# A change to a kernel

A Trainium2 kernel in raw Bass. Each change is traced through the code before it is run; then its result is given, and at the end why.

## The inputs

From the reference program:

~~~python
kernel_name = 'mk_hybrid_d1_jaxref_r8_9e6b59'
~~~

The reference program's inputs, by name, type and shape:

~~~text
L0_attn_a_x: float32 [8, 256, 256]
L0_attn_a_w_qkv: float32 [256, 768]
L0_attn_a_w_out: float32 [256, 256]
L0_attn_a_q_gain: float32 [16]
L0_attn_b_key: float32 [2, 256, 256]
L0_attn_b_value: float32 [2, 256, 256]
L0_attn_b_Wqkv: float32 [768, 256]
L0_attn_b_Wproj: float32 [256, 256]
L0_attn_b_bproj: float32 [256]
L0_ffn_router_w: float32 [256, 64]
L0_ffn_router_bias: float32 [64]
L0_ffn_wg: float32 [64, 256, 64]
L0_ffn_wu: float32 [64, 256, 64]
L0_ffn_wd: float32 [64, 64, 256]
L0_ffn_swg: float32 [2, 256, 256]
L0_ffn_swu: float32 [2, 256, 256]
L0_ffn_swd: float32 [2, 256, 256]
~~~

## The kernel

This version passes the check below. Parts that the changes do not touch are left out, as marked.

~~~python
from contextlib import ExitStack
import numpy as np
import concourse.bass as bass
from concourse import mybir
F32 = mybir.dt.float32
BF16 = mybir.dt.bfloat16
I32 = mybir.dt.int32
U32 = mybir.dt.uint32
ALU = mybir.AluOpType
ACT = mybir.ActivationFunctionType
AX = mybir.AxisListType
P = 128
B, S, D = 8, 256, 256
# ... lines 14 to 18 left out
H, HD = 16, 16
# ... lines 20 to 24 left out
KR = len(TERMS) * HD
# ... lines 26 to 35 left out
EARLY = 6
class Signal:
    def __init__(self, sem, per_run):
        self.sem, self.per_run = sem, per_run
# ... lines 40 to 53 left out
def build(nc, t):
    with ExitStack() as ctx:
# ... lines 56 to 59 left out
        X = sb("X", [P, NT, D])
# ... lines 61 to 76 left out
        hot = sb("hot", [P, H])
# ... lines 78 to 85 left out
        weights = [sb(f"weights{r}", [P, 2048]) for r in range(2)]
        wqk = [w[:, 0:1024].rearrange("p (c n) -> p c n", c=KC) for w in weights]
        wv = [w[:, 1024:1536].rearrange("p (c n) -> p c n", c=KC) for w in weights]
        wo = [w[:, 1536:2048].rearrange("p (c n) -> p c n", c=KC) for w in weights]
# ... lines 90 to 103 left out
        v_all = big[:, 0:NT * D].rearrange("p (i h d) -> p i h d", i=NT, h=H)
# ... lines 105 to 107 left out
        arena = sb("arena", [P, 12288])
        qs = [arena[:, 4096 * i:4096 * i + 2048].bitcast(BF16).rearrange("p (h n) -> p h n", h=H) for i in range(3)]
        ks = [arena[:, 4096 * i + 2048:4096 * i + 4096].bitcast(BF16).rearrange("p (h n) -> p h n", h=H) for i in range(3)]
        cload = arena[:, 0:5 * P]
        gu_slot = [arena[:, 2048 * i:2048 * i + 2048] for i in range(4)] + [weights[0][:, :]]
        down_slot = [arena[:, 8192 + 1024 * i:9216 + 1024 * i] for i in range(4)] + [tables[:, :]]
        fixed_gu = [gu_slot[i // GROUP][:, 512 * (i % GROUP):512 * (i % GROUP) + 512].rearrange("p (t n) -> p t n", t=2) for i in range(FRING)]
        fixed_d = [down_slot[i // GROUP][:, 256 * (i % GROUP):256 * (i % GROUP) + 256] for i in range(FRING)]
        spill = sb("spill", [P, 3072])
        over_gu = [spill[:, 512 * i:512 * i + 512].rearrange("p (t n) -> p t n", t=2) for i in range(RING)]
        over_d = [spill[:, 2048 + 256 * i:2304 + 256 * i] for i in range(RING)]
        xpair = [big[:, 512 * i:512 * i + 512].rearrange("p (t d) -> p t d", t=2) for i in range(XRING)]
        gring = [spill[:, D * i:D * (i + 1)] for i in range(12)] + [tables[:, D * i:D * (i + 1)] for i in range(GRING - 12)]
        tmp = sb("tmp", [P, 8800])
        qr = [tmp[:, 0:1024], tmp[:, 1024:2048]]
        sq = tmp[:, 2048:3072]
        nrm = tmp[:, 3072:3328]
        rinv = tmp[:, 3328:3584]
        qf = [tmp[:, 3584:4608], tmp[:, 4608:5632]]
# ... lines 127 to 132 stand in the diff
        yrow = tmp[:, 7680:8192]
        yt = tmp[:, 8192:8704]
        ytb = [arena[:, 1024 + 512 * i:1536 + 512 * i] for i in range(2)]
        mx = tmp[:, 8704:8736].rearrange("p (t h) -> p t h", h=H)
        hide = sb("hide", [P, 2 * P], BF16)
        masked = sb("masked", [P, 2, 3 * P], BF16)
        rs = tmp[:, 8752:8760]
        rem = tmp[:, 8760:8776]
        nmx = [sb(f"nmx{i}", [P, GT])[:, :] for i in range(2)]
        place_prod = spill[:, 0:1024]
        lb = spill[:, 0:256]
        pairk = spill[:, 256:512].bitcast(BF16).rearrange("p (a n) -> p a n", a=GT)
        slotmap = spill[:, 1024:1280].rearrange("p (i e) -> p i e", i=GT)
        far = spill[:, 1280:1536].rearrange("p (i e) -> p i e", i=GT)
        old_at, new_at, moved, grown, limit = (spill[:, 1536 + 64 * k:1600 + 64 * k] for k in range(5))
        tiles = [spill[:, 1856:1920], spill[:, 1920:1984]]
        cmp = spill[:, 1984:2048]
        ends = [spill[:, 2048:2112], spill[:, 2112:2176]]
        msk = [spill[:, 2176 + 128 * i:2304 + 128 * i].bitcast(BF16) for i in range(2)]
# ... lines 152 to 179 left out
        ps = [ctx.enter_context(nc.psum_tensor(f"ps{i}", [P, 512], F32)) for i in range(8)]
# ... lines 181 to 192 left out
        p1_ready, res_ready, p2_ready, p3_ready = (signal(n, 8) for n in ("p1_ready", "res_ready", "p2_ready", "p3_ready"))
        parts_stored = [signal(f"parts_stored{i}", 16 * 8 * B // 2) for i in range(2)]
        stack_in = [signal(f"stack_in{i}", 16 * len(TERMS) * 2 * (3 if i < 2 else 2)) for i in range(3)]
        vb_ready, vpad = signal("vb_ready", 8), signal("vpad", 1)
        s1_done, mx_ready, mT_done = signal("s1_done", 128), signal("mx_ready", 128), signal("mT_done", 16)
        hi_ready, rem_ready, mid_ready, lo_ready = (signal(n, 16) for n in ("hi_ready", "rem_ready", "mid_ready", "lo_ready"))
        hide_ready = signal("hide_ready")
        neg_out, neg_spread = signal("neg_out", 16), signal("neg_spread", 16)
# ... lines 201 to 214 left out
        sd_done, sx_added = signal("sd_done", 8), signal("sx_added", 8)
# ... lines 216 to 247 left out
        pauses = [0]
        block = ctx.enter_context(nc.Block())
        barriers = {}
        def barrier(e, name):
            barriers[name] = barriers.get(name, 0) + 1
            e.drain().then_inc(phase_end.sem, 1)
            e.wait_ge(phase_end.sem, 3 * barriers[name])
        def down_bank(j, half):
            return ps[4 + j % 2 * 2 + half]
        def over_pair(m):
            return m // 2 + m % 2 * (FIXED // 2)
        def rows_of(table, s):
            first_row = (s // 2 if s % 2 == 0 else FIXED + over_pair(s // 2)) * 2 * P
            return table[first_row:first_row + 2 * P, :].rearrange("(t p) d -> p t d", p=P)
        def load_fixed(e, g):
            i, e0 = g % FSLOTS, 2 * GROUP * g
            gu = gu_slot[i].rearrange("p (e n) -> p e n", e=2 * GROUP)
            dn = down_slot[i].rearrange("p (m a n) -> p m a n", m=GROUP, a=2)
            e.dma_start(gu, t["we"][e0:e0 + 2 * GROUP, :, 0:4 * FF].rearrange("e p n -> p e n")).then_inc(fixed_in[i].sem, 16)
            down = t["we"][e0:e0 + 2 * GROUP, :, 4 * FF:].rearrange("(m t) (a f) n -> t a f m n", t=2, a=2)
# ... lines 268 to 274 stand in the diff
        def turn_bank(r, b):
            return ps[7] if b >= TB else ps[b if r == 0 else 2 + b]
        def rank_bank(r, g):
            return ps[6] if g else ps[1 if r == 0 else 4]
        @block.sync
        def _(sp):
            source = {name: dst for dst, name in CONSTS}
            def load_x(q):
                sp.dma_start(X[:, q * NT // 4:(q + 1) * NT // 4, :], x_tiles[:, q * NT // 4:(q + 1) * NT // 4, :]).then_inc(x_in[q].sem, 16)
            load_x(0)
            for name in FIRST:
                sp.dma_start(source[name], t[name]).then_inc(consts_in.sem, 16)
            load_x(1)
            for name in SECOND:
                sp.dma_start(source[name], t[name]).then_inc(heads_in.sem, 16)
            load_x(2)
            load_x(3)
            sp.dma_start(cload, t["cload"][:, 2048:]).then_inc(cload_in.sem, 16)
            for dst, name in CONSTS:
                if name not in FIRST + SECOND + ("cload",):
                    sp.dma_start(dst, t[name]).then_inc(later_in.sem, 16)
            def clear_tiles(b):
                n = NTILE // B
                sp.dma_start(xd.rearrange("(p a) d -> p a d", a=NTILE)[:, bass.ds(b * n, n), :],
                             zero[:, :].rearrange("p (a d) -> p a d", a=1).broadcast_to([P, n, D])).then_inc(zeroed.sem, 16)
            sp.wait_ge(setup_done.sem, 2)
            for r in range(2):
                def store_parts(b):
# ... lines 303 to 309 stand in the diff
                        for n, term in enumerate(TERMS):
                            src = parts[b].rearrange("s q n -> (s q) n").rearrange("(d k h) n -> k d h n", d=HD, h=H)[term[side] * 2 + side]
                            sp.dma_start(dst[HD * n:HD * n + HD, :, :], src).then_inc(stack_in[b % 3].sem, 16)
                sp.wait_ge(*hot_ready(r, 1))
                for i in range(1, 3):
                    sp.dma_start(ks[i][KR:KM, :, :], ks[0][KR:KM, :, :]).then_inc(hot_ready.sem, 16)
                for b in range(B):
                    store_parts(b)
                    if b == 2:
                        sp.wait_ge(cast_done.sem, 1)
# ... lines 320 to 328 stand in the diff
                    if r == 0:
                        clear_tiles(b)
                if r == 0:
                    clear_tiles(0)
                    clear_tiles(1)
                def load_over(m):
                    i = m % RING
                    pv = sp.value_load(te[0:1, over_pair(m):over_pair(m) + 1], min_val=0, max_val=EMPTY)
                    for half, ev in enumerate((pv & (E - 1), (pv >> 7) & (E - 1))):
                        w = t["we"][bass.ds(ev, 1)].rearrange("e p n -> (e p) n")
                        sp.dma_start(over_gu[i][:, half, :], w[:, 0:4 * FF], cond=(pv & 127) < E).then_inc(over_in[i].sem, 16)
                        sp.dma_start(over_d[i][FF * half:FF * half + FF].rearrange("f (a n) -> f a n", a=2),
                                     w[:, 4 * FF:].rearrange("(a f) n -> f a n", a=2), cond=(pv & 127) < E).then_inc(over_in[i].sem, 16)
                sp.wait_ge(*s2_done(r, B * H))
                if r == 1:
                    sp.wait_ge(op1_done.sem, B)
                if r == 0:
                    sp.wait_ge(op_done.sem, B)
                for g in range(FSLOTS):
                    load_fixed(sp, g)
                if r == 0:
                    for b in range(B):
                        n = NTILE // B
                        sp.dma_start(yd.rearrange("(p a) d -> p a d", a=NTILE)[64:, b * n:b * n + n, :],
                                     zero[64:, :].rearrange("p (a d) -> p a d", a=1).broadcast_to([64, n, D])).then_inc(y_zeroed.sem, 16)
                sp.wait_ge(*te_ready(r, 1))
                for m in range(RING):
                    load_over(m)
                for m in range(RING, FIXED):
                    sp.wait_ge(*ed_done(r, 2 * (m - RING) + 2))
                    load_over(m)
                    done = m - RING
                    if done % GROUP == GROUP - 1 and done + FRING < FIXED:
                        load_fixed(sp, (done + 1 + FRING) // GROUP - 1)
            for i in range(0, NT, TB):
                sp.wait_ge(*g_used(1, (i + TB) * K))
                sp.dma_start(out_tiles[:, i:i + TB, :], X[:, i:i + TB, :]).then_inc(stored.sem, 16)
            sp.wait_ge(stored.sem, 16 * NT // TB)
        @block.gpsimd
        def _(pool):
# ... lines 369 to 374 left out
            for r in range(2):
                def mark_heads(i):
                    pool.tensor_copy(ks[i][KR:KM, :, :], hot[KR:KM, :].rearrange("p (h o) -> p h o", o=1).broadcast_to([KM - KR, H, S])
# ... lines 378 to 393 left out
                pool.wait_ge(*p3_ready(r, B))
                for i in range(3):
                    pool.memset(vb[i][:, :, :, HD:HD + 1], 1.0)
                    pool.memset(vb[i][:, :, :, HD + 1:VW], 0.0).then_inc(vpad.sem, 1)
                pool.wait_ge(vpad.sem, 1 + 3 * (r + 1))
                def copy_v(b):
# ... lines 400 to 403 left out
                    pool.tensor_copy(vb[b % 3][:, :, :, 0:HD], v_all[:, b * TB:(b + 1) * TB, :, :]).then_inc(vb_ready.sem, 1)
# ... lines 405 to 409 left out
                def split_maxima(b, q):
# ... lines 411 to 415 left out
                    pool.wait_ge(*mx_ready(r, b * H + 8 * q + 8))
# ... lines 417 to 419 left out
                    pool.tensor_tensor(left, m, hi, ALU.subtract).then_inc(rem_ready.sem, 1)
# ... lines 421 to 423 left out
                    pool.tensor_tensor(lo, left, mid, ALU.subtract).then_inc(lo_ready.sem, 1)
                def normal_rows(b):
# ... lines 426 to 429 left out
                    for i in range(b * TB, b * TB + TB):
                        pool.tensor_scalar(xn_all[:, i, :], X[:, i, :], mv[:, i, 0:1], rstd[:, i:i + 1],
                                           ALU.subtract, ALU.mult).then_inc(rp_ready.sem, 1)
# ... lines 433 to 435 left out
                for s in range(B + 1):
# ... lines 437 to 451 left out
                    if s == 0:
                        for i in range(2):
                            pool.wait_ge(*parts_stored[i](r, 128 * B // 2))
# ... lines 455 to 508 left out
        def _(pe):
            pe.wait_ge(consts_in.sem, 16 * len(FIRST))
            def late_in(run, b, half):
                pe.wait_ge(*sg_ready(run, 2 * b + half))
                for w, bank in ((swg, ps[4]), (swu, ps[5])):
                    for j in range(2):
                        ch = half * 2 + j
                        for c in range(KC):
                            mm = pe.matmul(bank[:, j * S:(j + 1) * S], w[:, c, ch * P:(ch + 1) * P],
                                           xnt_all[:, c, b * S:b * S + S], start=(c == 0), stop=(c == KC - 1))
                mm.then_inc(gu_done.sem, 1)
            def late_out(run, b):
                pe.wait_ge(*sg_ready(run, 2 * b + 2))
                pe.wait_ge(*sx_added(run, b))
                for tt in range(TB):
                    for ch in range(SC):
                        mm = pe.matmul(ps[6][:, tt * D:(tt + 1) * D], late_g[(b - EARLY) % 2][:, ch, tt * P:(tt + 1) * P],
                                       swd[:, ch, :], start=(ch == 0), stop=(ch == SC - 1))
                mm.then_inc(sd_done.sem, 1)
            for r in range(2):
                if r == 1:
                    barrier(pe, "pe")
                def scores(b, h):
# ... lines 532 to 539 stand in the diff
                        mm = pe.matmul(bank[:, at:at + keys], qs[i][0:KR, h, tt * P:(tt + 1) * P],
                                       ks[i][0:KR, h, 0:keys], start=True, stop=True)
                    mm.then_inc(s1_done.sem, 1)
                def project_step(s, i, has):
                    if has[0]:
                        pe.wait_ge(*xn_ready(r, s * 2 + 2))
                        pe.wait_ge(*xt_ready(r, s))
                        for tt in range(TB):
                            for c in range(KC):
                                mm = pe.transpose(ps[0][:, c * S + tt * P:c * S + tt * P + P],
                                                  xn[:, tt, c * P:(c + 1) * P], ident[:, :])
                        mm.then_inc(xT_done.sem, 1)
                    if has[1] and r == 0:
                        if isinstance(s, int) and s == 1:
                            pe.wait_ge(heads_in.sem, 16 * len(SECOND))
                        pe.wait_ge(sq_ready.sem, s)
                        pe.wait_ge(nrm_ready.sem, s - 1)
                        for c in range(2 * KC):
                            mm = pe.matmul(ps[4][32 * c:32 * c + 32, 0:S], headsum[:, :], sq[:, c * S:(c + 1) * S],
                                           start=True, stop=True)
# ... lines 560 to 570 left out
                    if has[1] and r == 0:
# ... lines 572 to 577 left out
                        if isinstance(s, int) and s == B:
# ... lines 579 to 581 left out
                            scores(0, 0)
                            scores(0, 1)
# ... lines 584 to 588 left out
                                               wv[r][:, c, :], start=(c == 0), stop=(c == KC - 1))
                        mm.then_inc(v_done.sem, 1)
                    if has[1] and r == 0:
                        pe.wait_ge(qn_ready.sem, s * 3)
                        pe.wait_ge(rope_ready.sem, (s - 1) * 2)
                        for side in range(2):
                            mm = pe.matmul(ps[6][:, side * S:(side + 1) * S], rotm[:, :],
                                           qf[1 - i][:, side * 512:side * 512 + S], start=True, stop=True)
                        mm.then_inc(rot_done.sem, 1)
                if r == 0:
                    pipeline(pe, B, 2, 2, project_step)
                    pe.wait_ge(rope_ready.sem, 2 * B)
                    pe.wait_ge(nrm_ready.sem, B)
                else:
                    late_in(0, EARLY, 0)
                    late_in(0, EARLY, 1)
                    late_out(0, EARLY)
                    for b in range(B):
                        if b in (2, 3):
                            late_in(0, EARLY + 1, b - 2)
# ... lines 609 to 616 stand in the diff
                        pe.wait_ge(*neg_spread(r, b * 2 + h // 8 + 1))
                    if h == 0 and b < 3:
                        pe.wait_ge(*hot_ready(r, 1 if b == 0 else 33))
                    if b == 0 and h == 0:
                        pe.wait_ge(*v_out(r, B))
                    pe.wait_ge(*exp_ready(r, b * H + h - 1))
                    bank = ps[2 + h % 2]
                    for kb in range(TB):
                        q0 = kb * P if causal(r) else 0
                        mm = pe.matmul(bank[:, kb * S:kb * S + S - q0], ks[i][0:KM, h, kb * P:(kb + 1) * P],
                                       qs[i][0:KM, h, q0:S], start=True, stop=not causal(r))
                        if causal(r):
                            mm = pe.matmul(bank[:, kb * S:kb * S + P], identb, mask_t, start=False, stop=True)
                    mm.then_inc(s2_done.sem, 1)
                def weigh(b, g, kb):
                    if kb == 0:
                        if g == 0:
                            pe.wait_ge(*vb_ready(r, b + 1))
                        pe.wait_ge(*exp_ready(r, b * H + 4 * g + 4))
# ... lines 636 to 707 left out
                for s in range(B + 2):
                    first, second, third = s < B, 1 <= s <= B, s >= 2
                    for h in range(H + 1):
                        if first and h < H and s * H + h >= early_scores:
                            scores(s, h)
                        if second and h < H:
# ... lines 714 to 730 left out
                        if s == B and h == 0 and r == 0:
                            pe.wait_ge(*mx_ready(r, B * H))
# ... lines 733 to 763 left out
                def shared_in(s, half):
# ... lines 765 to 768 left out
                    for w, bank in ((swg, ps[half]), (swu, ps[2 + half])):
                        for j in range(2):
                            ch = half * 2 + j
                            for c in range(KC):
                                mm = pe.matmul(bank[:, j * S:(j + 1) * S], w[:, c, ch * P:(ch + 1) * P],
                                               xnt_all[:, c, s * S:s * S + S], start=(c == 0), stop=(c == KC - 1))
                    mm.then_inc(gu_done.sem, 1)
                def shared_out(s):
                    pe.wait_ge(*sg_ready(r, s * 2 + 2))
                    pe.wait_ge(*sx_added(r, s))
                    for tt in range(TB):
                        for ch in range(SC):
                            mm = pe.matmul(ps[4][:, tt * D:(tt + 1) * D], sg[s % 2][ch // 2][:, ch % 2, tt * P:(tt + 1) * P],
                                           swd[:, ch, :], start=(ch == 0), stop=(ch == SC - 1))
                    mm.then_inc(sd_done.sem, 1)
                def name_turn():
                    pe.wait_ge(*tef_ready(r, 1))
                    pe.transpose(ps[6][0:1, 3 * P:4 * P], tef, ident[:, :]).then_inc(teT_done.sem, 1)
                shared_in(0, 0)
                turn_normal(2)
                turn_normal(3)
                if r == 1:
                    ranks(0)
                logits(1)
                shared_in(0, 1)
                turn_normal(4)
# ... lines 795 to 820 stand in the diff
                    for tt in range(2):
                        for c in range(KC):
                            mm = pe.transpose(ps[s % 2][:, c * 2 * P + tt * P:c * 2 * P + tt * P + P],
                                              xpair[s % XRING][:, tt, c * P:(c + 1) * P], ident[:, :])
                    mm.then_inc(eT_done.sem, 1)
                def gate_up(j):
                    m = j // 2
                    if j % 2 == 0:
                        pe.wait_ge(*fixed_in[m // GROUP % FSLOTS](r, 80 * (m // FRING + 1)))
                        w = fixed_gu[m % FRING]
                    else:
                        pe.wait_ge(*over_in[m % RING](r, 64 * (m // RING + 1)))
                        w = over_gu[m % RING]
                    pe.wait_ge(*ext_ready(r, j + 1))
                    pe.wait_ge(*eh_ready(r, j - 1))
                    for part in range(2):
                        for c in range(KC):
                            for tt in range(2):
                                mm = pe.matmul(ps[2 + j % 2][FF * tt:FF * tt + FF, part * P:(part + 1) * P],
                                               w[:, tt, c * 2 * FF + part * FF:c * 2 * FF + part * FF + FF],
# ... lines 841 to 852 left out
                pe.wait_ge(*sg_ready(r, 2 * EARLY))
                for s in range(0, PAIRS + 4, 2):
# ... lines 855 to 857 left out
                    if s == 4:
                        pe.wait_ge(*sx_added(r, EARLY))
# ... lines 860 to 868 left out
                if r == 1:
                    barrier(pe, "pe")
                    for b in range(EARLY, B):
# ... lines 872 to 875 left out
        def _(act):
            def copy(dst, src):
                return act.activation(dst, src, ACT.Copy)
# ... lines 879 to 887 left out
            for r in range(2):
                if r == 1:
                    barrier(act, "act")
                def project_step(s, i, has):
                    if has[0]:
                        act.wait_ge(*xT_done(r, s + 1))
                        act.wait_ge(*v_done(r, s))
                        copy(xt[:, :, :].rearrange("p c n -> p (c n)"), ps[0][:, :]).then_inc(xt_ready.sem, 1)
                    if has[1]:
                        act.wait_ge(rinv_ready.sem, s - 1)
                        act.wait_ge(ss_done.sem, s)
                        act.activation(nrm, ps[4][:, 0:S], ACT.Sqrt, bias=epsu).then_inc(nrm_ready.sem, 1)
                    if has[2]:
                        act.wait_ge(qf_ready.sem, s - 1)
                        first_part(s - 2, i, qf[i])
                    for side in range(2):
                        if has[0]:
                            if side == 0:
                                act.wait_ge(qn_ready.sem, max((s - 1) * 3, 0) if isinstance(s, int) else (s - 1) * 3)
                            act.wait_ge(*qk_done(r, s * 2 + side + 1))
                            copy(qr[i][:, side * 512:(side + 1) * 512], ps[1 + side][:, :]).then_inc(qk_raw.sem, 1)
                        if has[2] and side == 0:
                            second_part(s - 2, i)
                    if has[0]:
                        act.wait_ge(*qk_raw(r, s * 2 + 2))
                        act.wait_ge(ss_done.sem, s)
                        act.activation(sq, qr[i], ACT.Square).then_inc(sq_ready.sem, 1)
                        act.wait_ge(*v_done(r, s + 1))
# ... lines 916 to 925 stand in the diff
                def normal_rows(b):
                    act.wait_ge(bve_ready.sem, b + 1)
                    act.activation(bsd[:, :], bve[:, :], ACT.Sqrt).then_inc(bsd_ready.sem, 1)
                    act.wait_ge(brstd_ready.sem, 2 * (b + 1))
                    act.wait_ge(*xT_done(r, b))
                    for tt in range(TB):
                        act.activation(xn[:, tt, :], X[:, b * TB + tt, :], ACT.Identity, bias=bshift[:, tt:tt + 1],
                                       scale=brstd[:, tt:tt + 1]).then_inc(xn_ready.sem, 1)
                def keep_x(b):
                    act.wait_ge(*xT_done(r, b + 1))
                    act.wait_ge(*v_done(r, b))
                    copy(xt[:, :, :].rearrange("p c n -> p (c n)"), ps[0][:, :]).then_inc(xt_ready.sem, 1)
                def keep_qk(b):
                    act.wait_ge(*res_ready(r, max(b - 1, 0)))
                    for side in range(2):
                        act.wait_ge(*qk_done(r, b * 2 + side + 1))
                        act.activation(qr[b % 2][:, side * 512:(side + 1) * 512], ps[1 + side][:, :], ACT.Copy,
                                       scale=HD ** -0.5 if side == 0 else 1.0).then_inc(qk_raw.sem, 1)
                    act.wait_ge(*qk_raw(r, b * 2 + 2))
                def keep_v(b):
                    act.wait_ge(*v_done(r, b + 1))
                    copy(v_all[:, b * TB:b * TB + TB, :, :].rearrange("p t h d -> p (t h d)"), ps[3][:, :]).then_inc(v_out.sem, 1)
# ... lines 948 to 950 left out
                else:
                    late_tanh(0, EARLY, 0)
                    mark_heads(0)
                    late_tanh(0, EARLY, 1)
                    normal_rows(0)
                    keep_x(0)
                    for b in range(B):
# ... lines 958 to 960 left out
                        first_part(b, b % 2, qr[b % 2])
# ... lines 962 to 964 left out
                        if b in (1, 2):
                            late_tanh(0, EARLY + 1, b - 1)
                        second_part(b, b % 2)
                def take_turned(b):
                    act.wait_ge(yT_done.sem, b + 1)
                    act.wait_ge(op_done.sem, b)
                    copy(yt, ps[6][:, :]).then_inc(yt_ready.sem, 1)
                def take_maxima(b, q):
                    act.wait_ge(*mT_done(r, b * 2 + q + 1))
                    act.wait_ge(*neg_spread(r, b * 2 + q - 1))
                    copy(negmax[KR:KM, q, :], ps[7][KR:KM, 0:S]).then_inc(neg_out.sem, 1)
                def take_group(b, g):
                    act.wait_ge(*pv_done(r, b * 4 + g + 1))
                    act.wait_ge(*oT_done(r, b * 4 + g - 1))
                    if b == 0 and g == 0:
                        act.wait_ge(*parts_stored[1](r, 128 * B // 2))
                    copy(ot[g % 2], ps[4][:, g % 2 * S:g % 2 * S + S]).then_inc(ot_ready.sem, 1)
                def exponent(b, h):
                    act.wait_ge(*s2_done(r, b * H + h + 1))
# ... lines 984 to 987 left out
                def keep_turned(b):
                    act.wait_ge(*rT_done(r, b + 1))
                    copy(xnt_all[:, :, b * S:b * S + S], turn_bank(r, b)[:, :].rearrange("p (c n) -> p c n", c=KC)).then_inc(xnt_ready.sem, 1)
                for s in range(B + 2):
                    first, second, third = s < B, 1 <= s <= B, s >= 2
                    for h in range(H):
# ... lines 994 to 1007 left out
                if r == 1:
                    for b in range(B):
                        act.wait_ge(yT1_done.sem, b + 1)
                        act.wait_ge(op1_done.sem, max(b - 1, 0))
                        copy(ytb[b % 2], ps[b % 2][:, :]).then_inc(yt1_ready.sem, 1)
# ... lines 1013 to 1040 left out
                for s in range(3, EARLY):
                    shared_tanh(s, 0)
                    shared_tanh(s, 1)
                def keep_rows(j):
                    act.wait_ge(*eT_done(r, j + 1))
                    act.wait_ge(*egu_done(r, j - 3))
                    copy(xdt[j % 4].rearrange("p c n -> p (c n)"), ps[j % 2][:, :]).then_inc(ext_ready.sem, 1)
                def first_results(j):
                    act.wait_ge(*ed_done(r, j + 1))
                    act.wait_ge(*y_out[j % YRING](r, 16 * (j // YRING)))
                    copy(ypair[j % YRING][:, 0, :], down_bank(j, 0)[:, 0:D]).then_inc(ya_ready.sem, 1)
# ... lines 1052 to 1071 left out
                if r == 1:
                    barrier(act, "act")
                    for b in range(EARLY, B):
# ... lines 1075 to 1077 left out
        def _(dve):
# ... lines 1079 to 1100 left out
            def normalise(b, done):
                for tt in range(TB):
                    at = bass.ds(b * TB + tt, 1)
                    dve.tensor_scalar(xn[:, tt, :], X[:, at, :].rearrange("p a d -> p (a d)"),
                                      mv[:, at, 0:1].rearrange("p a o -> p (a o)"), rstd[:, at],
                                      ALU.subtract, ALU.mult).then_inc(done.sem, 1)
# ... lines 1107 to 1120 left out
                for tt in range(TB):
                    dve.bn_stats(bstats[:, tt, :], X[:, bass.ds(b * TB + tt, 1), :].rearrange("p a d -> p (a d)")).then_inc(bstat_done.sem, 1)
                dve.wait_ge(bstat_done.sem, (b + 1) * TB)
                settle()
                for tt in range(TB):
                    dve.bn_aggr(bmv[:, tt, :], bstats[:, tt, :]).then_inc(baggr_done.sem, 1)
                dve.wait_ge(baggr_done.sem, (b + 1) * TB)
                settle()
                dve.wait_ge(bsd_ready.sem, b)
                dve.tensor_scalar(bve[:, :], bmv[:, :, 1], EPS_LN, None, ALU.add).then_inc(bve_ready.sem, 1)
            def batch_scale(b):
                dve.wait_ge(bsd_ready.sem, b + 1)
                dve.wait_ge(*xn_ready(1, b * TB))
                dve.reciprocal(brstd[:, :], bsd[:, :]).then_inc(brstd_ready.sem, 1)
                dve.wait_ge(brstd_ready.sem, 2 * b + 1)
                settle()
                dve.scalar_tensor_tensor(out=bshift[:, :], in0=bmv[:, :, 0], scalar=-1.0, in1=brstd[:, :],
                                         op0=ALU.mult, op1=ALU.mult).then_inc(brstd_ready.sem, 1)
            def split_rest(b):
# ... lines 1140 to 1149 stand in the diff
                                         op0=ALU.add, op1=ALU.mult).then_inc(sga_ready.sem, 1)
                dve.wait_ge(*sga_ready(run, 2 * b + half + 1))
                settle()
                dve.scalar_tensor_tensor(out=late_g[(b - EARLY) % 2][:, 2 * half:2 * half + 2, :].rearrange("p c n -> p (c n)"),
                                         in0=late_th[half], scalar=0.5, in1=ps[5][:, :],
                                         op0=ALU.mult, op1=ALU.mult).then_inc(sg_ready.sem, 1)
            def late_add(run, b):
                dve.wait_ge(*sd_done(run, b + 1))
                xb = X[:, b * TB:b * TB + TB, :]
                dve.tensor_tensor(xb, xb, ps[6][:, :].rearrange("p (t d) -> p t d", t=TB), ALU.add).then_inc(sx_added.sem, 1)
                dve.wait_ge(*sx_added(run, b + 1))
            for r in range(2):
# ... lines 1162 to 1168 stand in the diff
                    if causal(r):
                        dve.wait_ge(*mx_ready(r, b * H + h - 1))
                        for tt in range(TB):
                            ins = dve.tensor_tensor_reduce(masked[:, h % 2, tt * P:tt * P + tt * P + P], bank[:, tt * P:tt * P + tt * P + P],
                                                           hide[:, P - tt * P:2 * P], -1.0, 3.0e38, ALU.add, ALU.min, mx[:, tt, h:h + 1])
                    else:
                        ins = dve.tensor_reduce(mx[:, 0:TB, h], bank[:, :].rearrange("p (t n) -> p t n", t=TB), AX.X, ALU.max, negate=True)
                    ins.then_inc(mx_ready.sem, 1)
                def project_step(s, i, has):
                    if has[0]:
                        dve.wait_ge(*xT_done(r, s))
                        if isinstance(s, int) and s in (0, 2):
                            dve.wait_ge(*rstd_ready(r, s // 2 + 1))
                        normalise(s, xn_ready)
                    if isinstance(s, int) and s == 0:
                        quarter_stats(1)
                    if isinstance(s, int) and s == 1:
                        quarter_stats(2)
                        quarter_stats(3)
# ... lines 1188 to 1192 left out
                    if has[2]:
# ... lines 1194 to 1202 left out
                        if isinstance(s, int) and s == B + 1:
                            maximum(0, 2)
                            maximum(0, 3)
# ... lines 1206 to 1209 left out
                    if has[2]:
                        n = s - 2
                        src, part = qf[i], pt[i]
                        dve.wait_ge(*p1_ready(r, n + 1))
                        dve.wait_ge(*p2_ready(r, n))
                        dve.wait_ge(*p3_ready(r, n))
                        dve.tensor_tensor(res, src, part[:, 0, :], ALU.subtract).then_inc(res_ready.sem, 1)
                        if isinstance(s, int) and s == B + 1:
                            maximum(0, 4)
                        dve.wait_ge(*p2_ready(r, n + 1))
                        dve.tensor_tensor(part[:, 2, :], res, part[:, 1, :], ALU.subtract).then_inc(p3_ready.sem, 1)
                    if has[1]:
                        raw, q = qr[1 - i], qf[1 - i]
# ... lines 1223 to 1230 left out
                    if isinstance(s, int) and s == B:
                        maximum(0, 0)
                        maximum(0, 1)
                if r == 0:
                    pipeline(dve, B, 2, 2, project_step)
                else:
                    late_gate(0, EARLY, 0)
                    for b in range(B):
                        combine(0, b, b % 2, range(0, 6))
                        if b >= 2:
                            split_rest(b - 2)
                        if b == 0:
                            late_gate(0, EARLY, 1)
                        if b == 1:
                            late_add(0, EARLY)
                        if b in (3, 4):
                            late_gate(0, EARLY + 1, b - 3)
                        if b == 5:
                            late_add(0, EARLY + 1)
                        combine(0, b, b % 2, range(6, TB * K))
                        batch_norm(b)
# ... lines 1252 to 1266 stand in the diff
                    dve.wait_ge(*oT_done(r, b * 4 + g + 1))
                    o4 = ps[6][:, 0:2 * P].rearrange("p (t j w) -> p t j w", t=TB, j=4)
                    rs3 = rs.rearrange("p (t j o) -> p t j o", t=TB, o=1)
                    dve.reciprocal(rs3, o4[:, :, :, HD:HD + 1]).then_inc(rs_ready.sem, 1)
                    dve.wait_ge(*rs_ready(r, b * 4 + g + 1))
                    if r == 0:
                        y4 = yrow.rearrange("p (t g j d) -> p t g j d", t=TB, g=4, j=4)[:, :, g, :, :]
                    else:
                        y4 = y_all.rearrange("p (b t) d -> p t b d", t=TB)[
                            :, :, (4 * g) % B:(4 * g) % B + 4, b * (2 * HD) + HD * (g // 2):b * (2 * HD) + HD * (g // 2) + HD]
                    dve.tensor_tensor(y4, o4[:, :, :, 0:HD], rs3.broadcast_to([P, TB, 4, HD]), ALU.mult).then_inc(y_ready.sem, 1)
                def add_out(s, added, out):
                    b = s - 1
                    xb = X[:, bass.ds(b * TB, TB), :]
                    dve.tensor_tensor(xb, xb, out[:, :].rearrange("p (t d) -> p t d", t=TB), ALU.add).then_inc(added.sem, 1)
                    dve.wait_ge(added.sem, s)
                    settle()
                    for tt in range(TB):
                        dve.bn_stats(stats[:, bass.ds(b * TB + tt, 1), :].rearrange("p a o -> p (a o)"),
# ... lines 1286 to 1339 left out
                def place(g):
# ... lines 1341 to 1351 left out
                    link(dve.tensor_tensor(grown, now, was, ALU.subtract))
                    link(dve.tensor_tensor_scan(end, one64, grown, 0.0 if g == 0 else ends[(g + 1) % 2][:, E - 1:E], ALU.mult, ALU.add))
                    link(dve.tensor_tensor(new_at, end, now, ALU.subtract))
                    link(dve.tensor_scalar(new_at, new_at, float(P), float((E - 1) * P), ALU.mult, ALU.add))
                    link(dve.tensor_tensor(moved, new_at, old_at, ALU.subtract))
# ... lines 1357 to 1371 left out
                for s in range(B + 2):
                    first, second, third = s < B, 1 <= s <= B, s >= 2
                    for h in range(H):
                        if first:
                            if s * H + h >= early_maxima:
                                maximum(s, h)
# ... lines 1378 to 1441 left out
                def add_shared(s):
# ... lines 1443 to 1445 left out
                    dve.tensor_tensor(xb, xb, ps[4][:, :].rearrange("p (t d) -> p t d", t=TB), ALU.add).then_inc(sx_added.sem, 1)
# ... lines 1447 to 1466 left out
                for s in range(4, EARLY):
                    shared_gate(s)
                    add_shared(s - 1)
                add_shared(EARLY - 1)
                dve.wait_ge(*ex_ready(r, GROUPS))
                def gated(j):
                    bank = ps[2 + j % 2]
                    dve.wait_ge(*eth_ready(r, j + 1))
                    dve.scalar_tensor_tensor(out=eg[j % 2], in0=eth[j % 2], scalar=1.0, in1=bank[:, 0:P],
# ... lines 1476 to 1478 left out
                    dve.scalar_tensor_tensor(out=eh[j % 4], in0=eg[j % 2], scalar=0.5, in1=bank[:, P:2 * P],
# ... lines 1480 to 1493 left out
                if r == 1:
                    barrier(dve, "dve")
                    late_gate(r, EARLY, 0)
                    combine(r, 0, 0)
                    late_gate(r, EARLY, 1)
                    combine(r, 1, 1)
                    late_add(r, EARLY)
                    late_gate(r, EARLY + 1, 0)
                    combine(r, 2, 0)
                    late_gate(r, EARLY + 1, 1)
                    combine(r, 3, 1)
                    late_add(r, EARLY + 1)
# ... lines 1506 to 1508 left out
EVEN_FIRST = list(range(0, H, 2)) + list(range(1, H, 2))
def constants():
    eye = np.eye(P, dtype=np.float32)
    cload = np.zeros((P, 2048 + 5 * P), np.float32)
    sel = cload[:, 0:2048].reshape(P, H, P)
    for part in range(3):
        for h in range(H):
# ... lines 1516 to 1519 left out
    half = HD // 2
    rotm = np.zeros((P, P), np.float32)
    for m in range(P):
        rotm[m + half if m % HD < half else m - half, m] = -1.0 if m % HD < half else 1.0
# ... lines 1524 to 1528 left out
    headsum[np.arange(P), np.arange(P) // HD] = 1.0
    headsel = np.zeros((P, 2 * KC, P), np.float32)
    for c in range(2 * KC):
        headsel[32 * c + np.arange(P) // HD, c, np.arange(P)] = 1.0
# ... lines 1533 to 1536 left out
def layout(v):
# ... lines 1538 to 1540 left out
    w = g["L0_attn_a_w_qkv"].reshape(D, 3, H, HD)[:, :, EVEN_FIRST, :].reshape(D, 3 * D)
    a["wqk0"], a["wv0"] = chunked(w[:, :2 * D]), chunked(w[:, 2 * D:])
    a["wo0"] = chunked(g["L0_attn_a_w_out"].reshape(H, HD, D)[EVEN_FIRST].reshape(D, D))
    a["gain"] = np.repeat(g["L0_attn_a_q_gain"][EVEN_FIRST], HD).reshape(KC, P).T
    w = g["L0_attn_b_Wqkv"].reshape(H, 3, HD, D).transpose(3, 1, 0, 2).reshape(D, 3 * D)
# ... lines 1546 to 1556 left out
def kernel(**inputs):
# ... lines 1558 to 1563 left out
    t["parts"] = nc.dram_tensor("parts", (B, 3, 2 * D, S), BF16, kind="Internal").ap()
# ... lines 1565 to 1569 left out
~~~

## The check

Each version is built for the chip and then run in the instruction-level simulator with its race detector on. The run must end, and the outputs must be finite and agree with the reference within bounds. A version can fail by a data race, a semaphore race, a deadlock, NaN or inf, wrong values, a read of memory that it has not written, or a refusal by the build. The simulator fills memory that was never written with NaN and refuses most reads of bytes that still belong to an earlier tile. The race detector takes semaphore waits and drains, with what follows from them, as order. Queue order serves between TensorE's matmuls and transposes, except in the row-tile case below; on another engine it does not order a compute instruction's write after an earlier compute instruction's read, whatever the distance. It also counts as data races, when nothing orders them, two engines on one PSUM bank and 32-partition quadrant, reads included; two matmuls from different row tiles of one tiling mode into one bank and quadrant; and two Pool instructions in which different Q7 cores both read or both write the same 16 partitions, the cores being counted from each operand's start partition. A wait on an engine's compute instruction covers its earlier compute instructions. Most reads of SBUF or PSUM bytes last written under another tensor's name are refused, padding included.

## Change 1, to the kernel above

~~~diff
--- before.py
+++ after.py
@@ -127,6 +127,8 @@
         res = tmp[:, 5632:6656]
         rt = tmp[:, 6656:7168]
         pt = [at.bitcast(BF16).rearrange("p (s n) -> p s n", s=3) for at in (arena[:, 8192:9728], tmp[:, 7168:8704])]
+        late_parts = weights[0][:, 0:1536].bitcast(BF16).rearrange("p (s n) -> p s n", s=3)
+        parts_of = [pt, (late_parts, pt[1])]
         prob = [tmp[:, 512 * i:512 * i + 512] for i in range(8)]
         vb = [tmp[:, 4096 + 1024 * i:5120 + 1024 * i].rearrange("p (t h w) -> p t h w", t=TB, h=H) for i in range(3)]
         ot = [tmp[:, 7168 + 256 * i:7424 + 256 * i] for i in range(2)]
@@ -268,7 +270,9 @@
             for half in range(2):
                 for a in range(2):
                     e.dma_start(dn[FF * half:FF * half + FF, :, a, :], down[half, a]).then_inc(fixed_in[i].sem, 16)
-        def score_bank(n):
+        def score_bank(r, n):
+            if r == 1 and n < H:
+                return ps[4 + n % 4 if n < H // 2 else (5, 4, 6)[(n - H // 2) % 3]]
             return ps[(0, 1, 5)[n % 3]]
         def causal(r):
             return r == 0
@@ -303,7 +307,7 @@
                     sp.wait_ge(*p3_ready(r, b + 1))
                     dst = parts[b].rearrange("s q n -> (s q) n").rearrange("(d k h) n -> h d k n", d=HD, h=8)
                     for h8 in range(8):
-                        sp.dma_start(dst[h8], pt[b % 2][HD * h8:HD * h8 + HD].rearrange("p s (c n) -> p (s c) n", c=4)
+                        sp.dma_start(dst[h8], parts_of[r][b % 2][HD * h8:HD * h8 + HD].rearrange("p s (c n) -> p (s c) n", c=4)
                                      ).then_inc(parts_stored[b % 2].sem, 16)
                 def load_stack(b):
                     for side, dst in ((0, qs[b % 3]), (1, ks[b % 3])):
@@ -320,9 +324,12 @@
                     if b in (2, 4):
                         sp.wait_ge(*parts_stored[b // 2 - 1](r, 128))
                         load_stack(b // 2 - 1)
+                    if b == 5 and r == 1:
+                        sp.wait_ge(*parts_stored[0](r, 256))
+                        load_stack(2)
                 for i in range(2):
                     sp.wait_ge(*parts_stored[i](r, 128 * B // 2))
-                for b in range(2, B):
+                for b in range(2 if r == 0 else 3, B):
                     if b >= 3:
                         sp.wait_ge(*s2_done(r, (b - 2) * H))
                     load_stack(b)
@@ -532,8 +539,8 @@
                     i, n = b % 3, b * H + h
                     if h == 0:
                         pe.wait_ge(*stack_in[i](r, 16 * len(TERMS) * 2 * (b // 3 + 1)))
-                    pe.wait_ge(*mx_ready(r, n - 2))
-                    bank = score_bank(n)
+                    pe.wait_ge(*mx_ready(r, n - 3 if r == 1 and n < H // 2 else n - 2))
+                    bank = score_bank(r, n)
                     for tt in range(TB):
                         keys = (tt + 1) * P if causal(r) else S
                         at = tt * P if causal(r) else tt * S
@@ -609,8 +616,15 @@
                         if b == 4:
                             late_out(0, EARLY + 1)
                         project_step(b, b % 2, (True, False))
+                        if b == 5:
+                            pe.wait_ge(*sx_added(0, B))
+                        if b in (5, 6):
+                            for h in range(4 * b - 20, 4 * b - 16):
+                                scores(0, h)
+                    for h in range(8, H):
+                        scores(0, h)
                     pe.wait_ge(*qk_raw(r, 2 * B))
-                early_scores = 2 if r == 0 else 0
+                early_scores = 2 if r == 0 else H
                 def probs(b, h):
                     i = b % 3
                     if h % 8 == 0:
@@ -795,26 +809,26 @@
                 ranks(1)
                 turn_normal(5)
                 logits(2)
+                shared_out(0)
                 shared_in(1, 0)
-                shared_out(0)
                 turn_normal(6)
                 shared_in(1, 1)
                 turn_normal(7)
                 ranks(2)
                 logits(3)
+                shared_out(1)
                 shared_in(2, 0)
-                shared_out(1)
                 shared_in(2, 1)
                 ranks(3)
+                shared_out(2)
                 shared_in(3, 0)
-                shared_out(2)
                 shared_in(3, 1)
                 name_turn()
+                shared_out(3)
                 for s in range(4, EARLY):
                     shared_in(s, 0)
-                    shared_out(s - 1)
                     shared_in(s, 1)
-                shared_out(EARLY - 1)
+                    shared_out(s)
                 def turn_rows(s):
                     pe.wait_ge(*xd_in[s % XRING](r, 16 * (s // XRING + 1)))
                     pe.wait_ge(*ext_ready(r, s - 1))
@@ -916,10 +930,10 @@
                         copy(v_all[:, bass.ds(s * TB, TB), :, :].rearrange("p t h d -> p (t h d)"), ps[3][:, :]).then_inc(v_out.sem, 1)
                 def first_part(n, k, src):
                     act.wait_ge(*parts_stored[k](r, (n - (k if not isinstance(n, int) else n % 2)) * 64))
-                    copy(pt[k][:, 0, :], src).then_inc(p1_ready.sem, 1)
+                    copy(parts_of[r][k][:, 0, :], src).then_inc(p1_ready.sem, 1)
                 def second_part(n, k):
                     act.wait_ge(*res_ready(r, n + 1))
-                    copy(pt[k][:, 1, :], res).then_inc(p2_ready.sem, 1)
+                    copy(parts_of[r][k][:, 1, :], res).then_inc(p2_ready.sem, 1)
                 def mark_heads(i):
                     copy(ks[i][KR:KM, :, :], hot[KR:KM, :].rearrange("p (h o) -> p h o", o=1).broadcast_to([KM - KR, H, S])
                          ).then_inc(hot_ready.sem, 1)
@@ -1140,10 +1154,10 @@
                 dve.wait_ge(*p1_ready(1, b + 1))
                 dve.wait_ge(*p2_ready(1, b))
                 dve.wait_ge(*p3_ready(1, b))
-                dve.tensor_tensor(res, qr[b % 2], pt[b % 2][:, 0, :], ALU.subtract).then_inc(res_ready.sem, 1)
+                dve.tensor_tensor(res, qr[b % 2], parts_of[1][b % 2][:, 0, :], ALU.subtract).then_inc(res_ready.sem, 1)
             def split_last(b):
                 dve.wait_ge(*p2_ready(1, b + 1))
-                dve.tensor_tensor(pt[b % 2][:, 2, :], res, pt[b % 2][:, 1, :], ALU.subtract).then_inc(p3_ready.sem, 1)
+                dve.tensor_tensor(parts_of[1][b % 2][:, 2, :], res, parts_of[1][b % 2][:, 1, :], ALU.subtract).then_inc(p3_ready.sem, 1)
             def late_gate(run, b, half):
                 dve.wait_ge(*sth_ready(run, 2 * b + half + 1))
                 dve.scalar_tensor_tensor(out=late_th[half], in0=late_th[half], scalar=1.0, in1=ps[4][:, :],
@@ -1162,7 +1176,7 @@
                 if r == 1:
                     barrier(dve, "dve")
                 def maximum(b, h):
-                    bank = score_bank(b * H + h)
+                    bank = score_bank(r, b * H + h)
                     dve.wait_ge(*s1_done(r, b * H + h + 1))
                     if b and h % 8 == 0:
                         dve.wait_ge(*rem_ready(r, 2 * b - 1 + h // 8))
@@ -1252,15 +1266,18 @@
                         batch_scale(b)
                         if b >= 2:
                             split_last(b - 2)
+                        if b >= 6:
+                            for h in range(4 * b - 24, 4 * b - 20):
+                                maximum(0, h)
                     split_rest(B - 2)
-                    maximum(0, 0)
-                    maximum(0, 1)
                     split_last(B - 2)
                     split_rest(B - 1)
-                    maximum(0, 2)
-                    maximum(0, 3)
+                    maximum(0, 8)
+                    maximum(0, 9)
                     split_last(B - 1)
-                early_maxima = 5 if r == 0 else 4
+                    for h in range(10, H):
+                        maximum(0, h)
+                early_maxima = 5 if r == 0 else H
                 def group(b, g):
                     if g == 0 and r == 0:
                         dve.wait_ge(yT_done.sem, b)
~~~

### Trace

1. Hunks in the diff's order.
 - `late_parts`, `parts_of`: in run 1, parts slot 0 moves from `arena[:, 8192:9728]` to `weights[0][:, 0:1536]`. Slot 1 stays at `tmp[:, 7168:8704]`.
 - `score_bank(r, n)`: run 1, n<8 uses ps[4..7]; n 8..15 uses (5,4,6). All else is unchanged.
 - `store_parts` reads `parts_of[r]`.
 - SP: `load_stack(2)` runs at b=5 in run 1, and the later loop starts at 3.
 - `scores`: waits n-3 for run 1, n<8.
 - PE projection: scores 0..3 after step 5, 4..7 after step 6, 8..15 after step 7; `early_scores = H`.
 - PE shared part: each `shared_out(s)` comes before `shared_in(s+1, 0)`.
 - ACT `first_part`/`second_part` and DVE `split_rest`/`split_last` use `parts_of`.
 - DVE `maximum` is re-timed; `early_maxima = H`.

2. Shape and legality of `late_parts`: 1536 fp32 words make 3072 bf16, so s=3, n=1024, matching `qr` and `res` (1024). It is SBUF, written by ACT and DVE and read by DMA, all legal. In run 0 `parts_of[0]` is `pt`, so nothing moves. DVE's `split_*` name `parts_of[1]` and are called only in the run 1 branch.

3. Is weights[0] free when run 1 writes it? It is `gu_slot[4]`, filled by `load_fixed` in run 0 and read by PE's `gate_up` after `fixed_in`. ACT's `first_part(0)` follows `barrier(act, "act")`, and PE drains into that barrier after its run 0 experts. Run 1 projects from `wv[r]`, hence weights[1]. Refill as `gu_slot[4]` in run 1 follows `sp.wait_ge(*parts_stored[i](r, 128 * B // 2))` and `s2_done(r, B * H)`, so the store DMAs have read it. Whether `late_th` or `late_g` lies in weights[0] is in left-out lines; nothing printed puts it there.

4. Are the slot's bytes read under `late_parts` always written first? For b=0: `first_part` writes plane 0 (p1), DVE subtracts after `p1_ready(1, 1)`, `second_part` writes plane 1 after `res_ready(1)`, and `split_last` writes plane 2 after `p2_ready`. SP waits `p3_ready(r, 1)`. For b=2, `first_part` waits parts_stored[0] at 128; for b=6 at 384. Write after read is ordered.

5. Can `parts_stored[0](r, 256)` at b=5 be met by a mix of increments? Stores 0 and 2 give 256, and store 4 is already issued. Store 4 waited `p3_ready(5)`, which needs `first_part(4)`, which waited (4-0)*64 = 256. So 256 was complete before store 4 began, and `load_stack(2)` reads finished DRAM.

6. Is qs[2]/ks[2] free for this early load? qs[2] is arena 8192..10239, formerly parts slot 0 and in run 0 the down slots. Run 0's readers end before the barrier, and this DMA follows p3_ready of run 1. `late_parts` removes the old conflict. The `ks[i][KR:KM]` copies touch other partitions. stack_in[2] gets two loads (b=2, 5) as `2` in its per_run says; the loop from 3 loads 3..7, so none is doubled or dropped. b=2 has no earlier reader in run 1, so the absent s2 wait is not missed.

7. Banks ps[4..6] before scores(0,0). Late work for batch 7 writes ps[4], ps[5] in PE steps 2 and 3 and ps[6] at step 4. ACT's `late_tanh` is awaited by DVE through `sth_ready`; `late_gate` reads ps[4] and ps[5], and `late_add` reads ps[6] and raises sx_added. New `pe.wait_ge(*sx_added(0, B))` is 8: the last late add of run 0, covering those DVE reads. ps[7] was last used in run 0, behind the barrier.

8. Reuse among early scores. n=4 reuses ps[4] after mx≥1 (n=0 read); n=7 reuses ps[7] after mx≥4. n=8, ps[5], waits 6 (n=5 read). n=9, ps[4], waits 7 (n=4 read). n=10, ps[6], waits 8 (n=6 read). n=11 waits 9 (n=8 read); n=15, ps[4], waits 13 (n=12 read). Then n=16 is ps[1], freed by `qk_raw(r, 2 * B)`; n=17 is ps[5], waits 15 (n=14 read); n=18 is ps[0], already copied out by ACT for xt_ready. Each count fits.

9. Other users of ps[4], ps[6], ps[7] afterwards. `take_maxima` reads ps[7]; the split behind it waits `mx_ready(r, 8)`, so n=3 and 7 are read. `weigh(0,0,...)` fills ps[4] after `exp_ready(4)`, hence after probs(0,3). By that point in PE order scores(1,2) waited mx≥16, so n=15 on ps[4] and n=13 on ps[6] have been read.

10. Deadlock: DVE at b=6 takes maxima 0..3, needing PE scores after step 5. Step 5 needs ACT rows of batch 5, and ACT's `second_part(4)` needs `split_rest(4)`, which DVE issues earlier in the same iteration. stack_in[0] needs store 2, p3_ready(3), from `split_last(2)` at DVE b=4. At b=7 maxima 4..7 need PE after step 6, whose scores wait mx≤4, given at b=6. PE step 7 needs DVE's `batch_scale(7)`, before those maxima. `split_rest(7)` needs qk of step 7, issued before scores 8..15. Maxima 8, 9 need scores 8, 9, which wait mx 6 and 7. n=11 waits 9, from maximum(8). No cycle appears.

11. Moving maximum 7 ahead of `split_rest(6)` and `split_rest(7)` lets the negated maxima be ready earlier. Could `exponent(0,0)` overwrite `prob[0]`, that is qr[0], while DVE reads it? ACT issues exponents only after `second_part(7)`, which waits `res_ready(r, 8)`, raised by `split_rest(7)`. That also covers ACT's own p1 read, which DVE awaited. vb waits `p3_ready(r, B)`, and `take_group` waits parts_stored[1] before writing `ot` over slot 1.

12. Shared expert order: `shared_out(s)` waits sg_ready 2s+2 and sx_added s. In DVE's printed loop gate(s) comes before add(s-1), and add(s-1) needs shared_out(s-1), already issued on PE. For s=4: in(4,0), in(4,1), gate(4), add(3), out(4), with no cycle. The final add(5) follows out(5). ps[4] reuse is held by sx_added. For s=0..3 the DVE and ACT orders are partly left out; out(0) now precedes only in(1,0), on which gate(0) has no printed dependence. In run 1 `rank_bank` group 0 is ps[4] too; its DVE read relative to gate(0) is in left-out lines.

13. Forecast: no fault on the printed lines. The riskiest new access is PE's early scores into ps[4..7] during run 1's projections, closed by `pe.wait_ge(*sx_added(0, B))` with the mx_ready counts. What remains is the unseen placement of the late buffers and the DVE order around gate(0). The version is expected to pass.

Verdict before the run: it passes the check (chance of passing: 77 in 100).

### Result

The version passed the check.

## Why change 1 passed

A near version failed with a data race:

~~~text
PsumBankConflict: PSUM bank conflict (core 0): PE WRITE(ps7) and the earlier DVE READ(ps7) both use PSUM bank 7, partitions 96-127, and nothing orders them: the earlier instruction is DVE instruction #1360 and engine PE is only synchronized with DVE instructions through #1356.
Prior Instruction I-21717 : DVE TensorReduce wait:S[s1_done]>=144 out=[dt.float32@tmp_set+8719:[[8800, 128], [16, 2]]] in=[dt.float32@ps7_set:[[512, 128], [256, 2], [1, 256]]] op=AluOpType.max axis=AxisListType.X negate=True  update:S[mx_ready]++1
[cut]
~~~

From that version to this one:

~~~diff
--- before.py
+++ after.py
@@ -272,5 +272,7 @@
                     e.dma_start(dn[FF * half:FF * half + FF, :, a, :], down[half, a]).then_inc(fixed_in[i].sem, 16)
         def score_bank(r, n):
-            return ps[4 + n % 4] if r == 1 and n < H else ps[(0, 1, 5)[n % 3]]
+            if r == 1 and n < H:
+                return ps[4 + n % 4 if n < H // 2 else (5, 4, 6)[(n - H // 2) % 3]]
+            return ps[(0, 1, 5)[n % 3]]
         def causal(r):
             return r == 0
@@ -538,5 +540,5 @@
                     if h == 0:
                         pe.wait_ge(*stack_in[i](r, 16 * len(TERMS) * 2 * (b // 3 + 1)))
-                    pe.wait_ge(*mx_ready(r, n - 3 if r == 1 and n < H else n - 2))
+                    pe.wait_ge(*mx_ready(r, n - 3 if r == 1 and n < H // 2 else n - 2))
                     bank = score_bank(r, n)
                     for tt in range(TB):
~~~

The weak place is PSUM bank 7, shared by the early scores of run 1 and by the spread maxima that ACT takes from `ps[7][KR:KM, 0:S]`.

In the near version `ps[4 + n % 4]` held for all n < 16, so n = 11 and n = 15 also used ps[7]. The named DVE read waits `s1_done` >= 144 = 128 + 16, which is run 1, n = 15. `scores(0, 15)` waited `mx_ready` for only 15 - 3 = 12. If maxima 10 to 15 are consecutive DVE instructions, n = 11 is #1356, the point through which PE was ordered. The PE write is not named. It is likely the spread of batch 0's first eight maxima, whose input needs only `pool.wait_ge(*mx_ready(r, b * H + 8 * q + 8))`, that is 8.

Here `(5, 4, 6)[(n - H // 2) % 3]` keeps n >= 8 off ps[7]. Its last early reader is n = 7, which that wait of 8 covers. With three banks, the n - 2 wait covers reuse: n = 15 on ps[4] waits 13, so n = 12 is read.

The deciding rule is the PSUM page's and the message's: two engines must not touch one bank and quadrant unordered.

The trace in hindsight. Step 9 decided it: the split waits `mx_ready(r, 8)`, "so n=3 and 7 are read", which is exactly what the near version lacked for n = 15. Step 8 gives the matching bank counts, and they recount correctly. Steps 3, 9 and 12 leaned on left-out lines: the placement of `late_th` and `late_g`, the PE instruction that fills ps[7], and the DVE order around the first shared gate. The pass settles in the simulator that none of these races or deadlocks on the schedule run; it settles nothing about the chip.

To carry over. When scores are moved early into PSUM banks that a later stage also fills, check that the later stage's wait count, or an earlier wait in PE order, covers the last reader of each such bank, as well as the reuse distance within the rotation.
